# A change to a kernel

A Trainium2 kernel in Tile. Each change is traced through the code before it is run; then its result is given, and at the end why.

## The inputs

The reference program's inputs, by name, type and shape:

~~~text
x: float32 [4096, 512]
adj: int32 [4096, 4096]
L0_gnn_WQ: float32 [512, 512]
L0_gnn_WK: float32 [512, 512]
L0_gnn_WV: float32 [512, 512]
L0_gnn_we: float32 [1, 64]
L0_gnn_be: float32 [1]
L1_gnn_W_self: float32 [512, 512]
L1_gnn_b_self: float32 [512]
L1_gnn_W_nb: float32 [512, 512]
L1_gnn_b_nb: float32 [512]
L1_gnn_W_comb: float32 [1024, 512]
L1_gnn_b_comb: float32 [512]
~~~

## The kernel

This version passes the check below. Parts that the changes do not touch are left out, as marked.

~~~python
from contextlib import ExitStack
import concourse.bass as bass
import concourse.tile as tile
from concourse import mybir
from concourse.bass import ds, ts
from concourse.masks import make_identity
from concourse._compat import with_exitstack
F32 = mybir.dt.float32
BF16 = mybir.dt.bfloat16
I32 = mybir.dt.int32
AF = mybir.ActivationFunctionType
ALU = mybir.AluOpType
AX = mybir.AxisListType
PSUM = bass.MemoryType.PSUM
DRAM = bass.MemoryType.DRAM
P = 128
D = 512
NC = D // P
H = 8
HD = D // H
EPS = 1e-5
NEG = -1.0e30
FLOOR = -1.0e29
TIE = -(2.0**-25)
def layernorm(nc, pool, x, xn, n):
    st = pool.tile([P, n, 6], F32, tag="ln_st", name="ln_st")
    mv = pool.tile([P, n, 2], F32, tag="ln_mv", name="ln_mv")
# ... lines 28 to 30 left out
    v = pool.tile([P, n], F32, tag="ln_v", name="ln_v")
    nc.vector.tensor_scalar(v, mv[:, :, 1], EPS, None, ALU.add)
    s = pool.tile([P, n], F32, tag="ln_s", name="ln_s")
    nc.scalar.activation(s, v, AF.Sqrt)
    r = pool.tile([P, n], F32, tag="ln_r", name="ln_r")
    nc.vector.reciprocal(r, s)
    c = pool.tile([P, n], F32, tag="ln_c", name="ln_c")
# ... lines 38 to 45 left out
def split3(nc, pool, src, d1, d2, d3, shape):
    nc.scalar.copy(d1, src)
    r = pool.tile(shape, F32, tag="split_r", name="split_r")
    nc.vector.tensor_tensor(r, src, d1, ALU.subtract)
    nc.scalar.copy(d2, r)
    nc.vector.tensor_tensor(d3, r, d2, ALU.subtract)
# ... lines 52 to 69 left out
):
    nc = tc.nc
    N = x.shape[0]
    KT = N // P
    TB = 4
    NB = KT // TB
    CH = 512
    NCH = N // CH
    HALF = N // 2
    G8 = 8
    NG = KT // G8
    GPH = NG // 2
    QCH = 1024
    dram = ctx.enter_context(tc.tile_pool(name="dram", bufs=1, space=DRAM))
    qT_d = dram.tile([2, KT, P, 2, P], F32, tag="qT_d", name="qT_d")
    kT_d = dram.tile([2, P, N], F32, tag="kT_d", name="kT_d")
    vS_d = dram.tile([P, KT, 4, 3, HD], BF16, tag="vS_d", name="vS_d")
    mT_d = dram.tile([KT, P, KT, P], BF16, tag="mT_d", name="mT_d")
    x1_d = dram.tile([N, D], F32, tag="x1_d", name="x1_d")
    cpool = ctx.enter_context(tc.tile_pool(name="const", bufs=1))
    ident = cpool.tile([P, P], F32, tag="ident", name="ident")
    make_identity(nc, ident)
    identb = cpool.tile([P, P], BF16, tag="identb", name="identb")
    nc.vector.tensor_copy(identb, ident)
    deg = cpool.tile([P, KT, N // QCH], F32, tag="deg", name="deg")
    with ExitStack() as l0:
        rpool = l0.enter_context(tc.tile_pool(name="resident", bufs=1))
        kT = rpool.tile([P, 2, N], F32, tag="kT", name="kT")
        vS = rpool.tile([P, KT, 4, 3, HD], BF16, tag="vS", name="vS")
        e_all = rpool.tile([P, KT, H], F32, tag="e_all", name="e_all")
        with ExitStack() as pa:
            wp = pa.enter_context(tc.tile_pool(name="w", bufs=1))
            ap = pa.enter_context(tc.tile_pool(name="a", bufs=2))
            pst = pa.enter_context(tc.tile_pool(name="pst", bufs=2, space=PSUM))
            psm = pa.enter_context(tc.tile_pool(name="psm", bufs=4, space=PSUM))
            pse = pa.enter_context(tc.tile_pool(name="pse", bufs=1, space=PSUM))
            def load_x(b):
                xt = ap.tile([P, TB, D], F32, tag="xt", name="xt")
                nc.sync.dma_start(
                    xt, x[ds(b * TB * P, TB * P), :].rearrange("(t p) f -> p t f", p=P)
                )
                return xt
            nxt = load_x(0)
            ws = []
            for name, w in (("wq", wqT), ("wk", wkT), ("wv", wvT)):
                t = wp.tile([P, NC, D], F32, tag=name, name=name)
# ... lines 116 to 118 left out
            web = wp.tile([P, 2], F32, tag="web", name="web")
# ... lines 120 to 124 left out
            beb = wp.tile([P, 1], F32, tag="beb", name="beb")
            nc.gpsimd.dma_start(beb, be.rearrange("(o d) -> o d", o=1).to_broadcast([P, 1]))
            for b in range(NB):
# ... lines 128 to 130 left out
                xn = ap.tile([P, TB, D], F32, tag="xn", name="xn")
                layernorm(nc, ap, xt, xn, TB)
                hT = ap.tile([P, NC, TB * P], F32, tag="hT", name="hT")
                for t in range(TB):
                    pt = pst.tile([P, NC, P], F32, tag="pt", name="pt")
# ... lines 136 to 138 left out
                qst = ap.tile([P, NC, TB * P], F32, tag="qst", name="qst")
                kst = ap.tile([P, 2, TB * P], F32, tag="kst", name="kst")
                for w_s, isq in ((wq_s, True), (wk_s, False)):
                    for e in range(NC):
                        pm = psm.tile([P, TB * P], F32, tag="pm", name="pm")
# ... lines 144 to 165 left out
                vst = ap.tile([P, TB, 4, 3, HD], BF16, tag="vst", name="vst")
                for t in range(TB):
                    pm = psm.tile([P, H, HD], F32, tag="pm", name="pv")
# ... lines 169 to 183 left out
                    pe = pse.tile([P, H], F32, tag="pe", name="pe")
# ... lines 185 to 196 left out
        with ExitStack() as pb:
            bp = pb.enter_context(tc.tile_pool(name="b", bufs=2))
            b3 = pb.enter_context(tc.tile_pool(name="b3", bufs=3))
            ps_s = pb.enter_context(tc.tile_pool(name="ps_s", bufs=2, space=PSUM))
            ps_t = pb.enter_context(tc.tile_pool(name="ps_t", bufs=2, space=PSUM))
            ps_a = pb.enter_context(tc.tile_pool(name="ps_a", bufs=2, space=PSUM))
            def load_tile(g, qt):
                qT = bp.tile([P, 2, P], F32, tag="qT", name="qT")
                nc.sync.dma_start(qT, qT_d[g, qt])
                xg = bp.tile([P, 2 * P], F32, tag="xg", name="xg")
                nc.sync.dma_start(xg, x[ts(qt, P), ts(g, 2 * P)])
                am = bp.tile([P, N], BF16, tag="am", name="am")
                for j in range(N // QCH):
                    at = b3.tile([P, QCH], I32, tag="adj", name="adj")
# ... lines 211 to 215 left out
            def mask_out(qt, am):
                for j in range(N // QCH):
                    mk = bp.tile([P, QCH], BF16, tag="mk", name="mk")
# ... lines 219 to 222 left out
                    pt = ps_t.tile([P, G8, P], BF16, tag="pt", name="ptm")
                    for i in range(G8):
                        nc.tensor.transpose(pt[:, i, :], mk[:, ts(i, P)], identb)
                    mT = bp.tile([P, G8, P], BF16, tag="mT", name="mT")
                    nc.scalar.copy(mT, pt)
                    nc.gpsimd.dma_start(mT_d[qt, :, ts(j, G8), :], mT)
            def compare(u, s, hf):
                S, m = u["S"][s], u["m"][s]
                hd = b3.tile([P, HALF], BF16, tag="hd", name="hd")
                nc.vector.tensor_scalar(
                    hd, S[:, ts(hf, HALF)], m[:, 1:2], TIE, ALU.subtract, ALU.is_ge
                )
                u["hd"][s, hf] = hd
            def scores(u, j):
                g, qt, pr = u["at"]
                for s in range(2):
                    pss = ps_s.tile([P, CH], F32, tag=f"ps{s}", name=f"ps{s}")
# ... lines 240 to 269 left out
            def transposed(u, k):
                s, gi = divmod(k, NG)
                hd = u["hd"][s, gi // GPH]
                pt = ps_t.tile([P, G8, P], BF16, tag="pt", name="pt")
                for i in range(G8):
                    nc.tensor.transpose(
                        pt[:, i, :], hd[:, ts((gi % GPH) * G8 + i, P)], identb
                    )
                hT = b3.tile([P, G8, P], BF16, tag="hdT", name="hdT")
                if k % 2 == 0:
                    nc.scalar.copy(hT, pt)
                else:
                    nc.vector.tensor_copy(hT, pt)
                return hT
            def values(u, k, hT):
                g, qt, pr = u["at"]
                s, gi = divmod(k, NG)
                if gi == 0:
                    u["av"] = ps_a.tile([P, 3 * HD], F32, tag="av", name="av")
# ... lines 289 to 297 left out
                if gi == NG - 1:
# ... lines 299 to 304 left out
                    if pr == 1 and s == 1:
                        xo = bp.tile([P, 2 * P], F32, tag="xo", name="xo")
# ... lines 307 to 313 left out
            NK = 2 * NG
            for ti in range(len(tiles) + 1):
                for pr in range(2):
                    u = None
                    if ti < len(tiles):
                        g, qt = tiles[ti]
                        if pr == 0:
                            qT, xg, am = loaded
                            o = bp.tile([P, 2 * P], F32, tag="o", name="o")
                        if g == 1 and qt == 0:
                            nc.sync.dma_start(kT[:, pr, :], kT_d[pr])
                        u = {
                            "at": (g, qt, pr), "qT": qT, "xg": xg, "am": am, "o": o,
                            "S": [b3.tile([P, N], F32, tag="S", name="S") for _ in range(2)],
                            "m": [b3.tile([P, 2], F32, tag=f"m{s}", name=f"m{s}") for s in range(2)],
# ... lines 329 to 333 left out
                    for j in range(max(NCH, NK)):
                        if u is not None and j < NCH:
                            scores(u, j)
                        if prev is not None and j < NK:
                            if j == GPH - 1:
                                compare(prev, 1, 0)
# ... lines 340 to 344 left out
                            hT = h1
                        if u is not None and j == NCH // 2 - 1:
                            rowmax(u, 0)
                    if prev is not None:
                        values(prev, NK - 1, hT)
                        pg, pqt, ppr = prev["at"]
                        if (pg, pqt) == (0, KT - 1):
                            nc.sync.dma_start(
                                vS[:, :, 2 * ppr : 2 * ppr + 2], vS_d[:, :, 2 * ppr : 2 * ppr + 2]
                            )
                    if u is not None:
                        rowmax(u, 1)
                        compare(u, 0, 0)
                        compare(u, 0, 1)
                        if pr == 0:
                            if g == 0:
                                mask_out(qt, am)
                        if pr == 0 and ti + 1 < len(tiles):
                            loaded = load_tile(*tiles[ti + 1])
                    prev = u
    with ExitStack() as l1:
        rp = l1.enter_context(tc.tile_pool(name="l1res", bufs=1))
        rdeg = rp.tile([P, KT], F32, tag="rdeg", name="rdeg")
# ... lines 368 to 370 left out
        Gs = rp.tile([P, KT, 3, D], BF16, tag="Gs", name="Gs")
        R = rp.tile([P, KT, D], F32, tag="R", name="R")
        with ExitStack() as pf:
            fp = pf.enter_context(tc.tile_pool(name="fold", bufs=1))
            pst = pf.enter_context(tc.tile_pool(name="pst1", bufs=2, space=PSUM))
            psm = pf.enter_context(tc.tile_pool(name="psm1", bufs=4, space=PSUM))
            wS = fp.tile([P, NC, D], F32, tag="wS", name="wS")
            wN = fp.tile([P, NC, D], F32, tag="wN", name="wN")
            bb = fp.tile([P, D], F32, tag="bb", name="bb")
            nc.sync.dma_start(bb, bcomb.rearrange("(o d) -> o d", o=1).to_broadcast([P, D]))
            with tc.tile_pool(name="foldtmp", bufs=1) as ft:
                for k, (wT, bias, dst) in enumerate(((wselfT, bself, wS), (wnbT, bnb, wN))):
                    wt = ft.tile([P, NC, D], F32, tag="wt", name="wt")
                    nc.sync.dma_start(wt, wT.rearrange("(c p) f -> p c f", p=P))
                    wc = ft.tile([P, NC, D], F32, tag="wc", name="wc")
                    nc.sync.dma_start(wc, wcomb[ts(k, D), :].rearrange("(c p) f -> p c f", p=P))
                    bc = ft.tile([P, NC], F32, tag="bc", name="bc")
                    nc.sync.dma_start(bc, bias.rearrange("(c p) -> p c", p=P))
                    bw = ft.tile([P, NC, P], F32, tag="bw", name="bw")
                    for c in range(NC):
                        nc.vector.tensor_copy(bw[:, c, :], bc[:, c : c + 1].to_broadcast([P, P]))
                    for i in range(NC):
                        pm = psm.tile([P, D], F32, tag="pm", name="pmw")
                        for c in range(NC):
# ... lines 395 to 397 left out
                            )
                        nc.scalar.copy(dst[:, i, :], pm)
                    pm = psm.tile([P, D], F32, tag="pm", name="pmb")
                    for c in range(NC):
# ... lines 402 to 405 left out
            fq = pf.enter_context(tc.tile_pool(name="f2", bufs=2))
            for qt in range(KT):
                xt = fq.tile([P, 1, D], F32, tag="xt", name="xt1")
                nc.sync.dma_start(xt[:, 0, :], x1_d[ts(qt, P), :])
                xn = fq.tile([P, 1, D], F32, tag="xn", name="xn1")
                layernorm(nc, fq, xt, xn, 1)
                pt = pst.tile([P, NC, P], F32, tag="pt", name="pt1")
                for c in range(NC):
                    nc.tensor.transpose(pt[:, c, :], xn[:, 0, ts(c, P)], ident)
                hT = fq.tile([P, NC, P], F32, tag="hT", name="hT1")
                nc.scalar.activation(hT, pt, AF.Relu)
                pg = psm.tile([P, D], F32, tag="pm", name="pg")
                pr_ = psm.tile([P, D], F32, tag="pm", name="pr")
                for dst, w in ((pg, wN), (pr_, wS)):
                    for c in range(NC):
                        nc.tensor.matmul(
                            dst, hT[:, c, :], w[:, c, :], start=(c == 0), stop=(c == NC - 1)
                        )
                split3(nc, fq, pg, Gs[:, qt, 0, :], Gs[:, qt, 1, :], Gs[:, qt, 2, :], [P, D])
                nc.vector.tensor_tensor(R[:, qt, :], pr_, bb, ALU.add)
        with ExitStack() as pc:
            cp = pc.enter_context(tc.tile_pool(name="c", bufs=3))
            psc = pc.enter_context(tc.tile_pool(name="psc", bufs=2, space=PSUM))
            for qt in range(KT):
                mT = cp.tile([P, KT, P], BF16, tag="mT1", name="mT1")
                nc.sync.dma_start(mT, mT_d[qt])
                x1 = cp.tile([P, D], F32, tag="x1", name="x1")
                nc.sync.dma_start(x1, x1_d[ts(qt, P), :])
                pa_ = psc.tile([P, D], F32, tag="agg", name="agg")
                for kt in range(KT):
                    for t in range(3):
                        nc.tensor.matmul(
                            pa_, mT[:, kt, :], Gs[:, kt, t, :],
                            start=(kt == 0 and t == 0), stop=(kt == KT - 1 and t == 2),
                        )
                y = cp.tile([P, D], F32, tag="y", name="y")
                nc.vector.scalar_tensor_tensor(
                    y, pa_, rdeg[:, qt : qt + 1], R[:, qt, :], ALU.mult, ALU.add
                )
                nc.vector.scalar_tensor_tensor(y, y, 0.0, x1, ALU.max, ALU.add)
                nc.gpsimd.dma_start(out[ts(qt, P), :], y)
SEG = 256
NPL = 4096 // SEG
LIST = 24
LEV = 4
BINS = 32
META = 64
M_PEN = LIST
M_DEG = 2 * LIST
M_LN = M_DEG + 1
M_RD = M_LN + 2
ROW = D + META
M_X = ROW
ROWX = ROW + D
CAPS = (24, 15, 14, 13, 12, 12, 12, 11, 11, 11, 10, 10, 10, 10, 9, 9,
        9, 9, 9, 8, 8, 8, 8, 8, 7, 7, 7, 7, 6, 6, 6, 5)
GRP = 4
GMAX = 6
DENSE = 8
MAGIC = 0x5F3759DF
def stats_of(nc, pool, x, mv):
    st = pool.tile([P, 6], F32, tag="st_s", name="st_s")
    nc.vector.bn_stats(st, x)
    nc.vector.bn_aggr(mv, st)
def newton(nc, pool, v, r, n, steps):
    c = pool.tile([P, n], F32, tag="nw_c", name="nw_c")
    for _ in range(steps):
        nc.vector.tensor_tensor(c, r, r, ALU.mult)
        nc.vector.tensor_tensor(c, c, v, ALU.mult)
        nc.vector.tensor_scalar(c, c, -0.5, 1.5, ALU.mult, ALU.add)
        nc.vector.tensor_tensor(r, r, c, ALU.mult)
# ... lines 477 to 479 left out
):
    nc = tc.nc
    N = x.shape[0]
    KT = N // P
    TB = 2
    NB = KT // TB
    dram = ctx.enter_context(tc.tile_pool(name="sdram", bufs=1, space=DRAM))
    K_d = dram.tile([N + P, ROWX], F32, tag="K_d", name="K_d")
    V_d = dram.tile([N * H, HD], F32, tag="V_d", name="V_d")
    G_d = dram.tile([N + P, D], F32, tag="G_d", name="G_d")
    W_d = dram.tile([N, SEG], F32, tag="W_d", name="W_d")
    X1_d = dram.tile([N, D], F32, tag="X1_d", name="X1_d")
    cp = ctx.enter_context(tc.tile_pool(name="sconst", bufs=1))
    ident = cp.tile([P, P], F32, tag="sid", name="sid")
    make_identity(nc, ident)
    identb = cp.tile([P, P], BF16, tag="sidb", name="sidb")
    nc.vector.tensor_copy(identb, ident)
    beb = cp.tile([P, 1], F32, tag="sbe", name="sbe")
    nc.gpsimd.dma_start(beb, be.rearrange("(o d) -> o d", o=1).to_broadcast([P, 1]))
    hio = cp.tile([P, H], F32, tag="hio", name="hio")
    nc.gpsimd.iota(hio, [[1, H]], base=0, channel_multiplier=0, allow_small_or_imprecise_dtypes=True)
    ones = cp.tile([P, P], F32, tag="s1", name="s1")
    nc.vector.memset(ones, 1.0)
    flags = cp.tile([P, KT], F32, tag="flags", name="flags")
    nc.vector.memset(flags, 0.0)
    nfl = [0]
    def flag_col():
        nfl[0] += 1
        return flags[:, nfl[0] - 1 : nfl[0]]
    perm = cp.tile([P, KT], I32, tag="perm", name="perm")
    sidx = cp.tile([P, KT, LIST], I32, tag="sidx", name="sidx")
    smeta = cp.tile([P, KT, 8], F32, tag="smeta", name="smeta")
    cnts = cp.tile([P, KT], F32, tag="cnts", name="cnts")
    wN = cp.tile([P, NC, D], F32, tag="swN", name="swN")
    bb = cp.tile([P, D], F32, tag="sbb", name="sbb")
    wp = ctx.enter_context(tc.tile_pool(name="sw", bufs=1))
    hT = wp.tile([P, KT, NC, P], F32, tag="hT_R", name="hTall")
    ws = {}
    def load_w(name, w, tag):
        t = wp.tile([P, NC, D], F32, tag=tag, name=name)
        nc.sync.dma_start(t, w.rearrange("(c p) f -> p c f", p=P))
        ws[name] = t
    V_w = V_d.rearrange("(n h) d -> n (h d)", h=H)
    def project(dst, h, w):
        for c in range(NC):
            nc.tensor.matmul(dst, h[:, c, :], w[:, c, :], start=(c == 0), stop=(c == NC - 1))
    def values(t, ps, pool, eng):
        pv = ps.tile([P, D], F32, tag="pm", name="pv")
        project(pv, hT[:, t], ws["wv"])
        vs = pool.tile([P, D], F32, tag="gs", name="vs")
        nc.scalar.activation(vs, pv, AF.Copy, scale=1.0 / H)
        eng.dma_start(V_w[ts(t, P), :], vs)
    EARLY_V = 22
    with ExitStack() as pa:
        lp = pa.enter_context(tc.tile_pool(name="sl", bufs=1))
        li = pa.enter_context(ExitStack())
        ap = li.enter_context(tc.tile_pool(name="sa", bufs=2))
        a3 = li.enter_context(tc.tile_pool(name="sa3", bufs=3))
        pst = pa.enter_context(tc.tile_pool(name="spst", bufs=2, space=PSUM))
        psm = pa.enter_context(tc.tile_pool(name="spsm", bufs=3, space=PSUM))
        psw = pa.enter_context(tc.tile_pool(name="spsw", bufs=2, space=PSUM))
        XB = 4
        def load_x(b):
            xt = ap.tile([P, XB, D], F32, tag="xt", name="xt")
            nc.sync.dma_start(
                xt, x[ds(b * XB * P, XB * P), :].rearrange("(t p) f -> p t f", p=P)
            )
            return xt
        def load_adj(t):
            halves = []
            for j in range(2):
                at = a3.tile([P, N // 2], I32, tag="adjt", name="adjt")
                nc.sync.dma_start(at, adj[ts(t, P), ts(j, N // 2)])
                halves.append(at)
            j, c = divmod(t * P, N // 2)
            blk = halves[j][:, c : c + P]
# ... lines 556 to 558 left out
            )
            return halves
        nxt = load_x(0)
        load_w("wk", wkT, "w_a")
        zero = lp.tile([P, D], F32, tag="s0", name="s0")
        nc.vector.memset(zero, 0.0)
        for c in range(0, ROWX, D):
            w = min(D, ROWX - c)
            nc.gpsimd.dma_start(K_d[N : N + P, c : c + w], zero[:, 0:w])
        nc.gpsimd.dma_start(G_d[N : N + P, :], zero)
        web = lp.tile([P, H, HD], F32, tag="swe", name="swe")
        for h in range(H):
            nc.gpsimd.dma_start(web[:, h, :], we.to_broadcast([P, HD]))
        planes = lp.tile([P, NPL, P], BF16, tag="planes", name="planes")
        for s in range(NPL):
            nc.gpsimd.tensor_scalar(planes[:, s, :], ident, float(2 ** (s + 8)), None, ALU.mult)
        jrow = lp.tile([P, SEG], BF16, tag="jrow", name="jrow")
        nc.gpsimd.iota(jrow, [[1, SEG]], base=0, channel_multiplier=0, allow_small_or_imprecise_dtypes=True)
        tri = lp.tile([P, P], BF16, tag="tri", name="tri")
# ... lines 578 to 582 left out
        onesb = lp.tile([P, P], BF16, tag="onesb", name="onesb")
        nc.vector.memset(onesb, 1.0)
        binv = lp.tile([P, BINS, KT], F32, tag="binv", name="binv")
# ... lines 586 to 589 left out
        pio = lp.tile([P, P], F32, tag="pio", name="pio")
        nc.gpsimd.iota(pio, [[1, P]], base=0, channel_multiplier=0, allow_small_or_imprecise_dtypes=True)
        pcol = lp.tile([P, 1], F32, tag="pcol", name="pcol")
        nc.gpsimd.iota(pcol, [[0, 1]], base=0, channel_multiplier=1, allow_small_or_imprecise_dtypes=True)
        sgb = lp.tile([P, 1], F32, tag="sgb", name="sgb")
        nc.vector.memset(sgb, -200.0)
        dg = lp.tile([P, KT], I32, tag="dg", name="dg")
        nc.gpsimd.dma_start(
            dg, bass.AP(tensor=adj.tensor, offset=adj.offset, ap=[[N + 1, P], [P * (N + 1), KT]])
        )
        selfs = lp.tile([P, KT], F32, tag="selfs", name="selfs")
        nc.gpsimd.tensor_scalar(selfs, dg, 0.0, None, ALU.is_gt)
        slot0 = lp.tile([P, KT], F32, tag="slot0", name="slot0")
# ... lines 603 to 607 left out
        top = lp.tile([P, KT, LIST], F32, tag="top", name="top")
        meta = lp.tile([P, KT, META], F32, tag="meta", name="meta")
        nc.gpsimd.memset(meta, 0.0)
        deg = meta[:, :, M_DEG]
        def words(t, at):
            pw = psw.tile([P, SEG], F32, tag="pw", name="pw")
            nc.tensor.matmul(pw, identb, jrow, start=True, stop=False)
            for j in range(2):
                mk = ap.tile([P, N // 2], BF16, tag="mkt", name="mkt")
# ... lines 617 to 619 left out
                for i in range(NPL // 2):
# ... lines 621 to 624 left out
                    )
            return pw
        def top24(dst, src, w1, w2):
            nc.vector.max(dst[:, 0:8], src)
            nc.vector.match_replace(w1, dst[:, 0:8], src, 0.0)
            nc.vector.max(dst[:, 8:16], w1)
            nc.vector.match_replace(w2, dst[:, 8:16], w1, 0.0)
            nc.vector.max(dst[:, 16:24], w2)
        def words_top(t, pw):
            ww = ap.tile([P, SEG], F32, tag="ww", name="ww")
            nc.scalar.copy(ww, pw)
            nc.gpsimd.dma_start(W_d[ts(t, P), :], ww)
            w1 = ap.tile([P, SEG], F32, tag="w1", name="w1")
            w2 = ap.tile([P, SEG], F32, tag="w2", name="w2")
            top24(top[:, t, :], pw, w1, w2)
        BATCHES = (0, 10, 20, 28, KT)
        NBM = 10
        def decode(t0, n):
            W = n * LIST
            src = top[:, t0 : t0 + n, :].rearrange("p t l -> p (t l)")
            nc.vector.tensor_reduce(flag_col(), top[:, t0 : t0 + n, LIST - 1], AX.X, ALU.max)
            wi = lp.tile([P, NBM * LIST], I32, tag="d_wi", name="d_wi")[:, :W]
            nc.vector.tensor_copy(wi, src)
            ji = lp.tile([P, NBM * LIST], I32, tag="d_ji", name="d_ji")[:, :W]
            nc.vector.tensor_scalar(ji, wi, SEG - 1, None, ALU.bitwise_and)
            jf = lp.tile([P, NBM * LIST], F32, tag="d_jf", name="d_jf")[:, :W]
            nc.vector.tensor_scalar(jf, ji, float(1 - 127 * SEG), None, ALU.add)
            nc.vector.tensor_scalar(wi, wi, 8, None, ALU.logical_shift_right)
            wf = lp.tile([P, NBM * LIST], F32, tag="d_wf", name="d_wf")[:, :W]
            nc.vector.tensor_copy(wf, wi)
            cand = lp.tile([P, NBM, LEV, LIST], F32, tag="d_cand", name="d_cand")[:, :n]
            eb = lp.tile([P, NBM * LIST], I32, tag="d_eb", name="d_eb")[:, :W]
            pb = lp.tile([P, NBM * LIST], I32, tag="d_pb", name="d_pb")[:, :W]
# ... lines 658 to 670 left out
            lf = lp.tile([P, NBM, LIST], F32, tag="d_lf", name="d_lf")[:, :n]
            w1 = lp.tile([P, LEV * LIST], F32, tag="d_w1", name="d_w1")
            w2 = lp.tile([P, LEV * LIST], F32, tag="d_w2", name="d_w2")
# ... lines 674 to 680 left out
            z = lp.tile([P, NBM, LIST], F32, tag="d_z", name="d_z")[:, :n]
# ... lines 682 to 702 left out
        for t in range(KT):
            b, i = divmod(t, XB)
            if i == 0:
# ... lines 706 to 708 left out
                mv = ap.tile([P, XB, 2], F32, tag="mv", name="mv")
                for k in range(XB):
                    stats_of(nc, ap, xt[:, k, :], mv[:, k, :])
                v = ap.tile([P, XB], F32, tag="rs_v", name="rs_v")
                nc.vector.tensor_scalar(v, mv[:, :, 1], EPS, None, ALU.add)
                g = ap.tile([P, XB], I32, tag="rs_h", name="rs_h")
                nc.vector.tensor_scalar(g, v.bitcast(I32), 1, None, ALU.logical_shift_right)
                rs = ap.tile([P, XB], F32, tag="rs_r", name="rs_r")
# ... lines 717 to 725 left out
            hn = ap.tile([P, D], F32, tag="hn", name="hn")
# ... lines 727 to 730 left out
            pw = words(t, at)
            if pend is not None:
                words_top(*pend)
                if pend[0] + 1 in BATCHES:
# ... lines 735 to 737 left out
            pt = pst.tile([P, NC, P], F32, tag="pt", name="pt")
            for c in range(NC):
                nc.tensor.transpose(pt[:, c, :], hn[:, ts(c, P)], ident)
            nc.scalar.copy(hT[:, t], pt)
            pk = psm.tile([P, D], F32, tag="pm", name="pk")
            project(pk, hT[:, t], ws["wk"])
            ks = ap.tile([P, D], F32, tag="ks", name="ks")
# ... lines 745 to 758 left out
        fo = pa.enter_context(tc.tile_pool(name="sfo", bufs=2))
        late_v = list(range(EARLY_V, KT))
        def more_values(n):
            for t in late_v[:n]:
                values(t, psm, fo, nc.gpsimd)
            del late_v[:n]
        more_values(4)
        rk = pa.enter_context(tc.tile_pool(name="srk", bufs=1))
        degc = rk.tile([P, KT], F32, tag="degc", name="degc")
        nc.vector.tensor_scalar(degc, deg, float(BINS - 1), None, ALU.min)
        oh = rk.tile([P, BINS, KT], BF16, tag="r_oh", name="r_oh")
# ... lines 770 to 772 left out
        tot = rk.tile([P, BINS * KT], F32, tag="r_tot", name="r_tot")
        acc = rk.tile([P, BINS * KT], F32, tag="r_acc", name="r_acc")
        ohf = oh.rearrange("p b t -> p (b t)")
        HF = BINS * KT // 2
        for k in range(2):
            p_t = psm.tile([P, HF], F32, tag="pm", name="r_pt")
            nc.tensor.matmul(p_t, onesb, ohf[:, ts(k, HF)], start=True, stop=True)
            nc.scalar.copy(tot[:, ts(k, HF)], p_t)
        more_values(2)
        one = binv.rearrange("p b t -> p (b t)")
# ... lines 783 to 785 left out
        for k in range(2):
            p_p = psm.tile([P, HF], F32, tag="pm", name="r_pp")
# ... lines 788 to 794 left out
        rank = rk.tile([P, KT], I32, tag="rank", name="rank")
        nc.vector.tensor_copy(rank, degc)
        ri = rk.tile([P, 2, KT], I32, tag="r_i", name="r_i")
        nc.vector.tensor_scalar(ri[:, 0, :], rank, P - 1, None, ALU.bitwise_and)
        nc.vector.tensor_scalar(ri[:, 1, :], rank, 7, None, ALU.logical_shift_right)
        rf = rk.tile([P, 2, KT], F32, tag="r_f", name="r_f")
        nc.vector.tensor_copy(rf, ri)
        ohr = rk.tile([P, KT, KT], F32, tag="r_ohr", name="r_ohr")
# ... lines 803 to 806 left out
        tk = rk.tile([P, KT, 2, KT], BF16, tag="r_tk", name="r_tk")
# ... lines 808 to 811 left out
        ohp = rk.tile([P, KT, P], BF16, tag="r_ohp", name="r_ohp")
# ... lines 813 to 816 left out
        pp = psm.tile([P, 2, KT], F32, tag="pm", name="r_pm")
# ... lines 818 to 821 left out
        p0 = rk.tile([P, KT], F32, tag="r_p0", name="r_p0")
        nc.vector.tensor_copy(p0, pp[:, 0, :])
        nc.vector.scalar_tensor_tensor(perm, pp[:, 1, :], float(P), p0, ALU.mult, ALU.add)
    with ExitStack() as pb:
        bp = pb.enter_context(tc.tile_pool(name="sb", bufs=2))
        xp = pb.enter_context(tc.tile_pool(name="sbx", bufs=8))
        gp = pb.enter_context(tc.tile_pool(name="sg", bufs=4))
        psq = pb.enter_context(tc.tile_pool(name="spsq", bufs=2, space=PSUM))
        pst = pb.enter_context(tc.tile_pool(name="spst2", bufs=2, space=PSUM))
        psm = pb.enter_context(tc.tile_pool(name="spsm2", bufs=4, space=PSUM))
        pb.enter_context(tc.manual_schedule())
        def gather(dst, src, idx):
            nc.gpsimd.indirect_dma_start(
                out=dst, out_offset=None, in_=src,
                in_offset=bass.IndirectOffsetOnAxis(ap=idx, axis=0),
            )
        def transposed(src):
            pt = pst.tile([P, NC, P], F32, tag="tr", name="tr")
            for c in range(NC):
                nc.tensor.transpose(pt[:, c, :], src[:, ts(c, P)], ident)
            return pt
        st = [dict() for _ in range(KT)]
        def rows(r):
            km = xp.tile([P, ROWX], F32, tag="km", name="km", bufs=8)
            gather(km, K_d[:, :], perm[:, r : r + 1])
            st[r].update(km=km, xg=km[:, M_X:ROWX])
        def lists(r):
            nc.vector.tensor_copy(sidx[:, r, :], st[r]["km"][:, D : D + LIST])
        def query_norm(r):
            s = st[r]
            nc.scalar.copy(smeta[:, r, :], s["km"][:, D + M_DEG : D + M_DEG + 8])
            s["hq"] = bp.tile([P, D], F32, tag="hn", name="hq")
            nc.scalar.activation(
                s["hq"], s["xg"], AF.Relu, bias=smeta[:, r, M_LN + 1 - M_DEG : M_LN + 2 - M_DEG],
                scale=smeta[:, r, M_LN - M_DEG : M_LN + 1 - M_DEG],
            )
        def query_turn(r):
            st[r]["hqp"] = transposed(st[r]["hq"])
        def query_copy(r):
            s = st[r]
            s["hqT"] = bp.tile([P, NC, P], F32, tag="hqT", name="hqT")
            nc.scalar.copy(s["hqT"], s["hqp"])
        def query(r):
            s = st[r]
            s["q"] = psq.tile([P, D], F32, tag="q", name="q")
            project(s["q"], s["hqT"], ws["wq"])
        def key_gathers(r):
            S = CAPS[r]
            tiles = [(st[r]["km"][:, 0:D].unsqueeze(1), 0, 1)]
            todo = []
            for g0 in range(1, S, GRP):
                g = min(GRP, S - g0)
                kg = gp.tile([P, GRP, D], F32, tag="kg", name="kg")
                for i in range(g):
                    todo.append((kg[:, i, :], K_d[:, :], sidx[:, r, g0 + i : g0 + i + 1]))
                tiles.append((kg[:, :g, :], g0, g))
            st[r]["kg"] = tiles
            return todo
        def value_gathers(r):
            s = st[r]
            s["o"] = xp.tile([P, D], F32, tag="o", name="o", bufs=2)
            return [(s["o"][:, ts(h, HD)], V_d[:, :], s["vi"][:, h : h + 1]) for h in range(H)]
        def scores(r):
            s = st[r]
            sc = bp.tile([P, LIST, H], F32, tag="sc", name="sc")
            for kk, g0, g in s["kg"]:
                pr = bp.tile([P, GRP, D], F32, tag="pr", name="pr", bufs=1)
# ... lines 889 to 891 left out
                nc.vector.tensor_reduce(
                    sc[:, g0 : g0 + g, :],
                    pr[:, :g, :].rearrange("p g (h d) -> p g h d", h=H), AX.X, ALU.add,
                )
            s["sc"] = sc
        def winners(r):
            s = st[r]
            S = CAPS[r]
            sc = s["sc"]
# ... lines 901 to 906 left out
            m = bp.tile([P, H], F32, tag="m", name="m")
# ... lines 908 to 920 left out
            win = bp.tile([P, H], F32, tag="win", name="win")
# ... lines 922 to 925 left out
            vi = xp.tile([P, H], I32, tag="vi", name="vi")
            nc.vector.tensor_tensor(vi, win, hio, ALU.add)
            s["vi"] = vi
        def layer1_stats(r):
            s = st[r]
            xo = xp.tile([P, D], F32, tag="xo", name="xo", bufs=2)
            nc.vector.tensor_tensor(xo, s["xg"], s["o"], ALU.add)
            nc.sync.dma_start(X1_d[ts(r, P), :], xo)
            mv = bp.tile([P, 2], F32, tag="mv1", name="mv1")
            stats_of(nc, bp, xo, mv)
            v = bp.tile([P, 1], F32, tag="v1", name="v1")
            nc.vector.tensor_scalar(v, mv[:, 1:2], EPS, None, ALU.add)
            rs = bp.tile([P, 1], F32, tag="rs1", name="rs1")
            nc.scalar.activation(rs, v, AF.Sqrt)
            s.update(xo=xo, mv=mv, v=v, rs=rs)
        def layer1_norm(r):
            s = st[r]
            xo, mv, v, rs = (s[k] for k in ("xo", "mv", "v", "rs"))
            nc.vector.reciprocal(rs, rs)
            newton(nc, bp, v, rs, 1, 1)
            nb = bp.tile([P, 1], F32, tag="nb1", name="nb1")
            nc.vector.scalar_tensor_tensor(nb, mv[:, 0:1], -1.0, rs, ALU.mult, ALU.mult)
            hn = bp.tile([P, D], F32, tag="hn1", name="hn1")
            nc.scalar.activation(hn, xo, AF.Relu, bias=nb, scale=rs)
            s["hn"] = hn
        def layer1_turn(r):
            st[r]["hnp"] = transposed(st[r]["hn"])
        def layer1_copy(r):
            s = st[r]
            s["hT1"] = bp.tile([P, NC, P], F32, tag="hT1", name="hT1")
            nc.scalar.copy(s["hT1"], s["hnp"])
        def layer1(r):
            s = st[r]
            for k, w in (("pg", wN), ("pr", wS)):
                s[k] = psm.tile([P, D], F32, tag="pm", name=k)
                project(s[k], s["hT1"], w)
        def layer1_move(r):
            s = st[r]
            s["gs"] = bp.tile([P, D], F32, tag="gs", name="gs")
            nc.scalar.copy(s["gs"], s["pg"])
        def layer1_out(r):
            s = st[r]
            own = bp.tile([P, D], F32, tag="own", name="own", bufs=1)
            nc.vector.scalar_tensor_tensor(
                own, s["pg"], smeta[:, r, M_RD + 1 - M_DEG : M_RD + 2 - M_DEG], bb,
                ALU.mult, ALU.add,
            )
            nc.vector.tensor_tensor(R[:, r, :], s["pr"], own, ALU.add)
        def scatter(r):
            nc.gpsimd.indirect_dma_start(
                out=G_d[:, :], out_offset=bass.IndirectOffsetOnAxis(ap=perm[:, r : r + 1], axis=0),
                in_=st[r]["gs"], in_offset=None,
            )
            st[r] = None
        nc.sync.dma_start(bb, bcomb.rearrange("(o d) -> o d", o=1).to_broadcast([P, D]))
        F = wp.tile([P, 4 * NC + 2, D], F32, tag="hT_R", name="sF")
        for k, (wT, bias) in enumerate(((wselfT, bself), (wnbT, bnb))):
# ... lines 983 to 987 left out
            bc = cp.tile([P, NC], F32, tag=f"bc{k}", name="bc")
# ... lines 989 to 993 left out
        wS = wp.tile([P, NC, D], F32, tag="w_b", name="swS")
        folded = [None, None]
        def fold(k):
            folded[k] = []
            wc = F[:, ds((2 * k + 1) * NC, NC), :]
            for i in range(NC):
                pm = psm.tile([P, D], F32, tag="pm", name="pmw")
                project(pm, F[:, ds(2 * k * NC, NC), ts(i, P)], wc)
                folded[k].append(pm)
        def fold_copy(k):
            for i, pm in enumerate(folded[k]):
                nc.scalar.copy((wS, wN)[k][:, i, :], pm)
            folded[k] = psm.tile([P, D], F32, tag="pm", name="pmb")
            project(
                folded[k], F[:, 4 * NC + k, :].rearrange("p (c q) -> p c q", q=P),
                F[:, ds((2 * k + 1) * NC, NC), :],
            )
        def fold_bias(k):
            nc.vector.tensor_tensor(bb, folded[k], bb, ALU.add)
# ... lines 1013 to 1016 left out
        def dense_words():
            wg = bp.tile([P, DENSE, SEG], F32, tag="pr", name="wg", bufs=1)
            for r in range(DENSE):
                gather(wg[:, r, :], W_d[:, :], perm[:, r : r + 1])
            return wg
        def dense_turn(wg):
            wT = wp.tile([P, 2, DENSE, P], I32, tag="w_a", name="wT")
            for a in range(0, DENSE, 2):
                pt = pst.tile([P, NC, P], F32, tag="tr", name="tr")
                for h in range(2):
                    for b in range(2):
                        nc.tensor.transpose(pt[:, 2 * h + b, :], wg[:, a + b, ts(h, P)], ident)
                nc.vector.tensor_copy(
                    wT[:, :, a : a + 2, :], pt.rearrange("p (h b) q -> p h b q", h=2)
                )
            return wT
        def on(step, r):
            if 0 <= r < KT:
                return step(r)
            return []
        for i in range(-5, KT + 8):
            if i == 5:
                R = wp.tile([P, KT, D], F32, tag="hT_R", name="sR")
            a, b = on(key_gathers, i), on(value_gathers, i - 2)
            while a or b:
                for q, n in ((a, max(1, round(len(a) / max(1, len(b))))), (b, 1)):
                    for g in q[:n]:
                        gather(*g)
                    del q[:n]
            on(rows, i + 5)
            if i == KT:
                wg = dense_words()
            on(query_copy, i + 2)
            on(layer1_copy, i - 5)
            on(layer1_move, i - 7)
            on(layer1_stats, i - 3)
            on(query_norm, i + 4)
            on(query, i + 1)
            on(layer1, i - 6)
            if i == KT + 2:
                wT = dense_turn(wg)
            for step, k in between.get(i, ()):
                step(k)
            on(scores, i)
            on(layer1_out, i - 7)
            on(scatter, i - 7)
            on(winners, i)
            on(query_turn, i + 3)
            on(layer1_turn, i - 4)
            on(layer1_norm, i - 3)
            on(lists, i + 4)
    fl = ExitStack()
    fp = fl.enter_context(tc.tile_pool(name="sfl", bufs=1))
    over = fp.tile([P, KT], F32, tag="over", name="over")
    r = 0
    while r < KT:
        e = r
        while e < KT and CAPS[e] == CAPS[r]:
            e += 1
        nc.vector.tensor_scalar(
# ... lines 1077 to 1082 left out
    with tc.tile_pool(name="spsf", bufs=1, space=PSUM) as psf:
        fm = fp.tile([P, 1], F32, tag="fm", name="fm")
        nc.vector.tensor_reduce(fm, over, AX.X, ALU.max)
        nc.vector.tensor_scalar(fm, fm, 256.0, None, ALU.is_ge)
        fps = psf.tile([1, 1], F32, tag="fp", name="fp")
        nc.tensor.matmul(fps, fm, ones[:, 0:1], start=True, stop=True)
        fi = cp.tile([1, 1], I32, tag="fi", name="fi")
        nc.vector.tensor_copy(fi, fps)
    fl.close()
    with ExitStack() as pd:
        dp = pd.enter_context(tc.tile_pool(name="sd", bufs=4))
        gp = pd.enter_context(tc.tile_pool(name="sdg", bufs=3))
        psd = pd.enter_context(tc.tile_pool(name="spsd", bufs=1, space=PSUM))
        order = pd.enter_context(ExitStack())
        order.enter_context(tc.manual_schedule())
        dacc = [psd.tile([P, D], F32, tag=f"da{r}", name="da") for r in range(DENSE)]
        masks, keys = {}, {}
        def dense_mask(s):
            mk = gp.tile([P, 2, DENSE, P], F32, tag="mk", name="mk")
            nc.vector.tensor_scalar(
                mk.rearrange("p h b q -> p (h b q)").bitcast(I32),
                wT.rearrange("p h b q -> p (h b q)"), 22 - s, 0x40000000,
                ALU.logical_shift_left, ALU.bitwise_and,
            )
            masks[s] = mk
        def dense_keys(s):
            gk = gp.tile([P, 2, D], F32, tag="gk", name="gk")
            nc.scalar.dma_start(
                gk, G_d[ds(s * SEG, SEG), :].rearrange("(h p) f -> p h f", p=P)
            )
            keys[s] = gk
        def dense_sum(s):
            todo = [(h, r) for h in range(2) for r in range(DENSE)]
            if s == NPL - 1:
                todo.sort(key=lambda hr: hr[1])
            for h, r in todo:
                nc.tensor.matmul(
                    dacc[r], masks[s][:, h, r, :], keys[s][:, h, :],
                    start=(s == 0 and h == 0), stop=(s == NPL - 1 and h == 1),
                )
        def load_x1(r):
            x1 = dp.tile([P, D], F32, tag="x1", name="x1")
            nc.sync.dma_start(x1, X1_d[ts(r, P), :])
            return x1
        def finish(r, acc, by, x1):
            y = dp.tile([P, D], F32, tag="y", name="y")
            nc.vector.scalar_tensor_tensor(y, acc, by, R[:, r, :], ALU.mult, ALU.add)
            nc.vector.scalar_tensor_tensor(y, y, 0.0, x1, ALU.max, ALU.add)
            done.append((r, y))
        def put():
            r, y = done.pop(0)
            nc.gpsimd.indirect_dma_start(
                out=out[:, :], out_offset=bass.IndirectOffsetOnAxis(ap=perm[:, r : r + 1], axis=0),
                in_=y, in_offset=None,
            )
        def halved(g, n):
            while n > 1:
                h = n // 2
                nc.vector.tensor_tensor(
                    g[:, 0:h, :], g[:, 0:h, :], g[:, n - h : n, :], ALU.add
                )
                n -= h
        half = cp.tile([P, DENSE], F32, tag="half", name="half")
        nc.vector.tensor_scalar(half, smeta[:, 0:DENSE, M_RD - M_DEG], 0.5, None, ALU.mult)
        done = []
        for s in range(NPL):
            dense_keys(s)
# ... lines 1150 to 1156 left out
        for r in range(DENSE, KT):
            n = CAPS[r] - 1
            x1 = load_x1(r)
            step = -(-n // -(-n // GMAX))
            parts = []
            for g0 in range(0, n, step):
                g = min(step, n - g0)
                gg = gp.tile([P, GMAX, D], F32, tag="gg", name="gg", bufs=4)
                for i in range(g):
                    nc.gpsimd.indirect_dma_start(
                        out=gg[:, i, :], out_offset=None, in_=G_d[:, :],
                        in_offset=bass.IndirectOffsetOnAxis(
                            ap=sidx[:, r, g0 + i + 1 : g0 + i + 2], axis=0
                        ),
                    )
                halved(gg, g)
                parts.append(gg)
            acc = parts[0][:, 0, :]
            for p in parts[1:]:
                nc.vector.tensor_tensor(acc, acc, p[:, 0, :], ALU.add)
            finish(r, acc, smeta[:, r, M_RD - M_DEG : M_RD + 1 - M_DEG], x1)
            calls += n + 1
            while s < NPL and calls >= pace * (s - 2) + 16:
                dense_mask(s)
                dense_sum(s)
                s += 1
            if len(done) > 2:
                put()
        for k in range(DENSE):
            finish(k, dacc[k], half[:, k : k + 1], load_x1(k))
            put()
        while done:
            put()
        order.close()
    return nc.values_load(fi[0:1, 0:1], min_val=0, max_val=P)
def kernel_body(tc, *args):
    left = sparse_path(tc, *args)
    with tc.If(left > 0):
        general_path(tc, *args)
def program(arrays):
    import concourse.bacc as _bacc
    nc = _bacc.Bacc("TRN2", target_bir_lowering=False, num_devices=1)
    args = [
        nc.dram_tensor(n, a.shape, mybir.dt.from_np(a.dtype), kind="ExternalInput").ap()
        for n, a in arrays.items()
    ]
    args.append(
        nc.dram_tensor("out_dram", arrays["x_dram"].shape, F32, kind="ExternalOutput").ap()
    )
    with tile.TileContext(nc) as tc:
        kernel_body(tc, *args)
    return nc
def layout(inputs):
    import numpy as np
    names = [
        ("x", False), ("adj", False), ("L0_gnn_WQ", True), ("L0_gnn_WK", True),
        ("L0_gnn_WV", True), ("L0_gnn_we", False), ("L0_gnn_be", False),
        ("L1_gnn_W_self", True), ("L1_gnn_b_self", False), ("L1_gnn_W_nb", True),
        ("L1_gnn_b_nb", False), ("L1_gnn_W_comb", False), ("L1_gnn_b_comb", False),
    ]
    return {
        f"{n}_dram": np.ascontiguousarray(np.asarray(inputs[n]).T if t else np.asarray(inputs[n]))
        for n, t in names
    }
def kernel(**inputs):
    from concourse.bass_utils import run_bass_kernel_spmd as _run
    arrays = layout(inputs)
    r = _run(program(arrays), [arrays], core_ids=[0])
    return r.results[0]["out_dram"]
~~~

## The check

Each version is built for the chip and then run in the instruction-level simulator with its race detector on. The run must end, and the outputs must be finite and agree with the reference within bounds. A version can fail by a data race, a semaphore race, a deadlock, NaN or inf, wrong values, a read of memory that it has not written, or a refusal by the build. The simulator fills memory that was never written with NaN and refuses most reads of bytes that still belong to an earlier tile. Tile gives a tile its slot at its first write; tiles of one tag take their slots in the order in which the code first writes them, while other ready work may be reordered; a deadlock over slots is found when the kernel is built.

## Change 1, to the kernel above

~~~diff
--- before.py
+++ after.py
@@ -831,10 +831,23 @@
         psm = pb.enter_context(tc.tile_pool(name="spsm2", bufs=4, space=PSUM))
         pb.enter_context(tc.manual_schedule())
         def gather(dst, src, idx):
-            nc.gpsimd.indirect_dma_start(
+            last[0] = nc.gpsimd.indirect_dma_start(
                 out=dst, out_offset=None, in_=src,
                 in_offset=bass.IndirectOffsetOnAxis(ap=idx, axis=0),
             )
+        def put_rows(dst, r, src):
+            if puts and puts[-1] is last[0]:
+                nc.gpsimd.memset(gap, 0.0)
+            new = nc.gpsimd.indirect_dma_start(
+                out=dst, out_offset=bass.IndirectOffsetOnAxis(ap=perm[:, r : r + 1], axis=0),
+                in_=src, in_offset=None,
+            )
+            for old in puts:
+                tc.declare_no_dep(new.ins, old.ins, reason="disjoint rows")
+            puts.append(new)
+            last[0] = new
+        puts, last = [], [None]
+        gap = cp.tile([P, 1], F32, tag="gap", name="gap")
         def transposed(src):
             pt = pst.tile([P, NC, P], F32, tag="tr", name="tr")
             for c in range(NC):
@@ -972,10 +985,7 @@
             )
             nc.vector.tensor_tensor(R[:, r, :], s["pr"], own, ALU.add)
         def scatter(r):
-            nc.gpsimd.indirect_dma_start(
-                out=G_d[:, :], out_offset=bass.IndirectOffsetOnAxis(ap=perm[:, r : r + 1], axis=0),
-                in_=st[r]["gs"], in_offset=None,
-            )
+            put_rows(G_d[:, :], r, st[r]["gs"])
             st[r] = None
         nc.sync.dma_start(bb, bcomb.rearrange("(o d) -> o d", o=1).to_broadcast([P, D]))
         F = wp.tile([P, 4 * NC + 2, D], F32, tag="hT_R", name="sF")
@@ -1034,36 +1044,50 @@
             if 0 <= r < KT:
                 return step(r)
             return []
-        for i in range(-5, KT + 8):
+        LAST = {
+            "value": {KT - 1: KT},
+            "stats": {KT - 1: KT + 1},
+            "turn": {KT - 3: KT, KT - 2: KT + 1, KT - 1: KT + 1},
+            "copy": {KT - 3: KT + 1, KT - 2: KT + 2, KT - 1: KT + 3},
+            "layer1": {KT - 4: KT + 1, KT - 3: KT + 2, KT - 2: KT + 2, KT - 1: KT + 3},
+            "move": {KT - 4: KT + 2, KT - 3: KT + 3, KT - 2: KT + 3, KT - 1: KT + 4},
+        }
+        def late(step, kind, i, lag):
+            out_ = []
+            for r in range(KT):
+                if LAST[kind].get(r, r + lag) == i:
+                    out_ += step(r) or []
+            return out_
+        for i in range(-5, KT + 5):
             if i == 5:
                 R = wp.tile([P, KT, D], F32, tag="hT_R", name="sR")
-            a, b = on(key_gathers, i), on(value_gathers, i - 2)
+            a, b = on(key_gathers, i), late(value_gathers, "value", i, 2)
             while a or b:
                 for q, n in ((a, max(1, round(len(a) / max(1, len(b))))), (b, 1)):
                     for g in q[:n]:
                         gather(*g)
                     del q[:n]
             on(rows, i + 5)
-            if i == KT:
-                wg = dense_words()
             on(query_copy, i + 2)
-            on(layer1_copy, i - 5)
-            on(layer1_move, i - 7)
-            on(layer1_stats, i - 3)
+            late(layer1_copy, "copy", i, 5)
+            late(layer1_move, "move", i, 7)
+            late(layer1_stats, "stats", i, 3)
             on(query_norm, i + 4)
             on(query, i + 1)
-            on(layer1, i - 6)
-            if i == KT + 2:
+            late(layer1, "layer1", i, 6)
+            if i == KT + 3:
                 wT = dense_turn(wg)
             for step, k in between.get(i, ()):
                 step(k)
             on(scores, i)
-            on(layer1_out, i - 7)
-            on(scatter, i - 7)
+            late(layer1_out, "move", i, 7)
+            late(scatter, "move", i, 7)
+            if i == KT + 1:
+                wg = dense_words()
             on(winners, i)
+            late(layer1_norm, "stats", i, 3)
             on(query_turn, i + 3)
-            on(layer1_turn, i - 4)
-            on(layer1_norm, i - 3)
+            late(layer1_turn, "turn", i, 4)
             on(lists, i + 4)
     fl = ExitStack()
     fp = fl.enter_context(tc.tile_pool(name="sfl", bufs=1))
@@ -1121,20 +1145,16 @@
                     start=(s == 0 and h == 0), stop=(s == NPL - 1 and h == 1),
                 )
         def load_x1(r):
-            x1 = dp.tile([P, D], F32, tag="x1", name="x1")
+            x1 = dp.tile([P, D], F32, tag="x1", name="x1", bufs=6)
             nc.sync.dma_start(x1, X1_d[ts(r, P), :])
             return x1
         def finish(r, acc, by, x1):
-            y = dp.tile([P, D], F32, tag="y", name="y")
+            y = dp.tile([P, D], F32, tag="y", name="y", bufs=8)
             nc.vector.scalar_tensor_tensor(y, acc, by, R[:, r, :], ALU.mult, ALU.add)
             nc.vector.scalar_tensor_tensor(y, y, 0.0, x1, ALU.max, ALU.add)
             done.append((r, y))
         def put():
-            r, y = done.pop(0)
-            nc.gpsimd.indirect_dma_start(
-                out=out[:, :], out_offset=bass.IndirectOffsetOnAxis(ap=perm[:, r : r + 1], axis=0),
-                in_=y, in_offset=None,
-            )
+            put_rows(out[:, :], *done.pop(0))
         def halved(g, n):
             while n > 1:
                 h = n // 2
@@ -1145,6 +1165,7 @@
         half = cp.tile([P, DENSE], F32, tag="half", name="half")
         nc.vector.tensor_scalar(half, smeta[:, 0:DENSE, M_RD - M_DEG], 0.5, None, ALU.mult)
         done = []
+        puts.clear()
         for s in range(NPL):
             dense_keys(s)
         ahead = 3
@@ -1163,12 +1184,7 @@
                 g = min(step, n - g0)
                 gg = gp.tile([P, GMAX, D], F32, tag="gg", name="gg", bufs=4)
                 for i in range(g):
-                    nc.gpsimd.indirect_dma_start(
-                        out=gg[:, i, :], out_offset=None, in_=G_d[:, :],
-                        in_offset=bass.IndirectOffsetOnAxis(
-                            ap=sidx[:, r, g0 + i + 1 : g0 + i + 2], axis=0
-                        ),
-                    )
+                    gather(gg[:, i, :], G_d[:, :], sidx[:, r, g0 + i + 1 : g0 + i + 2])
                 halved(gg, g)
                 parts.append(gg)
             acc = parts[0][:, 0, :]
@@ -1182,9 +1198,10 @@
                 s += 1
             if len(done) > 2:
                 put()
-        for k in range(DENSE):
-            finish(k, dacc[k], half[:, k : k + 1], load_x1(k))
-            put()
+            if r == KT - 2:
+                for k in range(DENSE):
+                    finish(k, dacc[k], half[:, k : k + 1], load_x1(k))
+                    put()
         while done:
             put()
         order.close()
~~~

### Trace

**1. The hunks in order.**
- `gather` records its instruction in `last[0]`. New `put_rows` scatters with `declare_no_dep` against all earlier `puts`, with a Pool `memset(gap)` between adjacent scatters. New tile `gap` in `cp`.
- `scatter` calls `put_rows` on `G_d`.
- The pb loop ends at `KT + 4`; `LAST`/`late` move tail steps. `dense_words` moves to KT+1, `dense_turn` to KT+3, `layer1_norm` ahead of the turns. Tags `o`, `xo`, `hn1`, `tr`, `hT1`, `pm`, `gs`.
- `x1` gets 6 slots, `y` 8; `put` uses `put_rows`; `puts.clear()`; the `gg` loads use `gather`; the dense finishes move to `r == KT - 2`.

**2. Names and operands.** `puts, last = [], [None]` runs before any call. `gather` closes over `nc` and `last` only, so rebinding `gp` in pd does not affect it. `put_rows(out[:, :], *done.pop(0))` supplies `(r, y)`, matching `(dst, r, src)`. `gap` is SBUF, written by Pool and never read. `late` uses `step(r) or []`, so steps returning None are harmless.

**3. Does every row still run once?** KT = 32. Values default to r+2, with 31 forced to 32; stats 31 is forced to 33. Turns: 28 and 29 at 32, 30 and 31 at 33. Copies: 28 and 29 at 33, 30 at 34, 31 at 35. layer1: 27 and 28 at 33, 29 and 30 at 34, 31 at 35. Moves: 27 and 28 at 34, 29 and 30 at 35, 31 at 36. The last trip is i = 36, so nothing is cut off. `scatter` sets `st[r] = None` after `layer1_out` in the same trip, and no later step uses that row.

**4. Producers before consumers.** Winners 31 is at i = 31, its values at 32, stats and norm at 33, turn at 33. Norm 29 and turn 29 share i = 32, and `late(layer1_norm...)` now stands before `late(layer1_turn...)`. A middle row, 10, keeps 12, 13, 14, 15, 16, 17.

**5. Can slot `o` deadlock?** At i = 32, o(30) takes o(28)'s slot, read at 31. o(31) takes o(29)'s, whose reader stats(29) is written later in the same trip. Pool therefore waits for Vector. Vector's stats(29) needs o(29), gathered at 31, and `km`; nothing in it needs a later Pool instruction. A write placed before its slot's last reader is also how `rows(i+5)` meets stats(i-3) with eight `km` slots. The wait graph has no cycle.

**6. The other tail slots.**
- `xo`: 30 and 31 take 28's and 29's; norms ran at 31 and 32.
- `hn1`: 30 and 31 take slots turned at 32.
- `tr`: turns 30 and 31 follow copies 28 and 29 at 33. `dense_turn` at 35 follows copies 30 and 31; its third and fourth tiles reuse slots its own Vector copies free.
- `hT1`: copy(29) on ScalarE at 33 waits for layer1(27) on TensorE at 33. That needs hT1(27), copied at 32, and `pm` slots of row 25, released at 32. Then layer1(28) waits for move(26) and out(26), both at 33; ScalarE reaches move(26) once copy(29) passes. Vector reaches out(26) after stats(30) and stats(31), which need o(30) and o(31); these close by step 5.
- At 34, layer1(29) and layer1(30) wait on moves and outs of 27 and 28, whose inputs exist. At 35, layer1(31) waits on row 29's.
- `gs`: 27..31 take slots scattered at least one trip earlier.

All chains point backwards.

**7. `wg`.** It shares tag `pr`, one slot of 8 KiB; the last scores use is i = 31, and it is now written at 33 and read at 35. `wT` uses `w_a`, after the last `query` at i = 30.

**8. Space in pd, in bytes.** `x1` 6·2048 = 12288; `y` 8·2048 = 16384; `gg` 4·12288 = 49152; `mk` 3·8192 = 24576; `gk` 3·4096 = 12288. Sum 114688. `wp`: 65536 plus `w_a` and `w_b` at 8192 each = 81920. `cp`: ident 512, identb 256, ones 512, flags, perm and cnts 384, sidx 3072, smeta 1024, wN 8192, bb 2048, seven small ones at 32 each 224; 16224. Total 212832. The Trainium skill's SBUF page gives about 208 KiB usable after the descriptor scratch, 212992. It fits on the printed tiles, with almost nothing to spare. A third `wp` tag in left-out lines would break it; none is printed.

**9. Scatters without order.** Could two write the same bytes? `perm` is built as a rank permutation, so rows are distinct across r and partitions; `G_d` and `out` lists are separate through `puts.clear()`. The skill's DMA page says DMAs are unordered without a semaphore and asks for unique indices within one DMA; both are harmless on disjoint rows. The edges removed are scatter to scatter only: `new.ins` against `old.ins`. The edge from each `G_d` writer to `dense_keys` and the `gg` gathers is not declared away. Whether the tracker still keeps every earlier scatter for that reader is builder behaviour no printed line settles; this remains the main risk.

**10. Adjacent scatters.** At 34, scatters 27 and 28 are adjacent, and `puts[-1] is last[0]` inserts the memset; likewise at 35 and 36. In pd, eight dense puts get one between each. Successive memsets of `gap` are on Pool, each core writing its own partitions.

**11. Dense finish at r = 30.** Are all `dense_sum` calls issued? `calls` adds CAPS[r]: rows 8..31 total 198, and through row 30 the sum is 193, from a zero start. s = 15 needs `13·pace + 16`. Finishing by 198 allows pace up to 14; finishing by 193 allows up to 13.6. `pace` is left out. An even spread, 198/16 = 12.375, gives 176.9, met at row 28. A pace between 13.6 and 14 would read `dacc` early; no printed line shows that.

**12. Finish queue.** At r = 30 at most two older entries are in `done`; eight finishes and eight puts leave two, row 31 adds one, and `while done` empties the list. Eight `y` slots cover that. Vector masks precede the finishes, so nothing in it waits on itself.

**13. Weighing.** No certain fault was found. The riskiest new access is the `G_d` read behind unordered scatters; it is closed as far as print goes by `declare_no_dep(new.ins, old.ins, ...)` naming scatters only. Next come `pace` at r = 30 and the thin margin in space. The forecast is a pass.

Verdict before the run: it passes the check (chance of passing: 68 in 100).

### Result

The version deadlocked.

~~~text
DeadlockException: Deadlock detected!
Tile pg_7606 (needed by I-7607, InstMatmult from kernel.py::525) is waiting for a slot of tag 'pm' of pool 'spsm2' (bufs=4); all of that tag's slots are held by pg_7567, pg_7577, pr_7572, pr_7582.
If the tiles on a line above must be live at the same time, raise bufs= for their tag or give some of them another tag.
  line 1241, in kernel: r = _run(program(arrays), [arrays], core_ids=[0])
  line 1223, in program: with tile.TileContext(nc) as tc:
~~~

## Trying a fix

The message says that `pg_7606` needs a slot of `pm`, while two rows' `pg` and `pr` hold all four. Holder numbers five apart mean two rows from one trip. They fit rows 29 and 30, placed at i = 34, with row 31 waiting at i = 35. There `layer1(31)` stands before `dense_turn` on TensorE, and its slot is freed by `layer1_out(29)` on Vector. Vector first reaches the `tensor_copy` of `dense_turn`, which waits for transposes queued behind `layer1(31)`. `manual_schedule` keeps that order, so the cycle closes. The change's `LAST` table filled all four slots in one trip and `i == KT + 3` put the turn between. With `layer1(31)` kept before `dense_turn` on TensorE, Vector must reach the outs before the turn's copies; moving the turn behind `scatter` supplies that and keeps the shortened tail.

~~~diff
--- before.py
+++ after.py
@@ -1076,6 +1076,4 @@
             on(query, i + 1)
             late(layer1, "layer1", i, 6)
-            if i == KT + 3:
-                wT = dense_turn(wg)
             for step, k in between.get(i, ()):
                 step(k)
@@ -1083,4 +1081,6 @@
             late(layer1_out, "move", i, 7)
             late(scatter, "move", i, 7)
+            if i == KT + 3:
+                wT = dense_turn(wg)
             if i == KT + 1:
                 wg = dense_words()
~~~

At i = 35 Vector now runs `layer1_out(29)` and `layer1_out(30)` straight away, their products being finished, so `layer1(31)` gets its slots and the transposes follow. `tr` is freed by copies 30 and 31, and `wg` stays live until the turn. No tile or byte is added. Faults that the deadlock may have hidden remain: the left-out `pace` against the finishes at r = 30, and the reads behind unordered scatters. Chance of passing: 76 in 100.

The patched version passed the check.

The pass confirms the cycle at i = 35: the edit only moves `dense_turn` behind the outs and `scatter`, and the slots suffice. It cures the fault and keeps every hunk of the change. Given up is the place of the turn's copies ahead of the outs on Vector. The turn could likely stand ahead of `layer1` instead; that was not run. The patched version was not run on a chip.

## Why change 1 failed

A slot is free only when the last use of its tile, read or write, has finished, and under `tc.manual_schedule()` each engine keeps code order. So nothing that the releasing engine must run first may wait for work queued behind the waiting instruction. The rule comes from the code's `manual_schedule()` and fits the message. Before the change one row ran a trip: `layer1(28)` beside `dense_turn` at i = 34 reused row 26's slots, released at i = 33.

On a chip. The build stops while the instructions are being ordered, so no program exists and nothing reaches a chip.

The trace in hindsight. Step 6 went wrong. It wrote "At 35, layer1(31) waits on row 29's." and closed with "All chains point backwards." For i = 33 it did ask what VectorE does before `layer1_out`; for i = 34 it said only that the inputs exist, and for i = 35 it did not ask. Step 1 had already noted `dense_turn` at KT+3, which is 35, and step 6 checked that function only for its `tr` slots. Listing both engines' instructions for that one trip would have shown the cycle.

Step 13's "No certain fault was found" fell with it. The recounts hold: 212832 bytes on the listed tiles, 198 and 193 in CAPS, 176.9 met at row 28. Step 5's reasoning on `o` stands on the printed lines, and the patched version passes with it untouched. The doubts in steps 8, 9 and 11, on space, the unordered scatters and `pace`, were not findings; the patched version leaves those lines alone and passes.

To carry over. When a change to a manually scheduled loop moves steps or issues more rows in a trip, list for every trip it touches which step frees each slot, and what that engine must run first, including one-off steps such as `dense_turn` that need the waiting engine.
